# Residual per-head GELU FFN over conditioned channel mixing of permuted features

A Trainium2 kernel in raw Bass, and a series of changes to it. Each change is traced through the code, then its result is given.

The kernel splits the 1024 permuted features and 2048 tokens into 32 tiles of 128 by 512, four tiles to a feature chunk, and gathers each tile into one of eight slots of `g`. A conditioning prologue computes the softmax over eight experts and fills `mix_w` and `mix_b`. Each tile is then transposed, mixed, multiplied by the up weights as high and low parts, passed through GELU, multiplied by the down weights, added to `g` and scattered out. The tensor, scalar and vector engines run this as a software pipeline through `steps`, while Pool gathers, scatters and splits weights and the sync engine loads weights two chunks deep. Counting semaphores order every handover, and the eight PSUM banks of `ps` are assigned by `HB`, `XB`, `TB` and `YB`.

## The reference

~~~python
import numpy as np
import jax
import jax.numpy as jnp
def _softmax(x, axis=-1):
    return jax.nn.softmax(x, axis=axis)
def _gelu(x):
    return jax.nn.gelu(x, approximate=True)
def _silu(x):
    return jax.nn.silu(x)
def _sigmoid(x):
    return jax.nn.sigmoid(x)
def _layernorm(x, axis=-1, eps=1e-05):
    m = jnp.mean(x, axis=axis, keepdims=True)
    v = jnp.var(x, axis=axis, keepdims=True)
    return (x - m) / jnp.sqrt(v + eps)
def _scatter_add(tgt, idx, src, axis=0):
    return tgt.at[idx].add(src)
def _segment_sum(src, seg, n):
    return jax.ops.segment_sum(src, seg, n)
kernel_name = 'mk_adaln_ffn_d1_seqx_r4_d0a503'
def setup_inputs(seed: int=0):
    np.random.seed(seed)
    _w = jnp.asarray
    def _rec_inputs():
        import jax
        import jax.numpy as jnp
        _rk = jax.random.key(seed)
        x = -0.000125 + 0.9999 * jax.random.normal(jax.random.fold_in(_rk, 1), (32, 64, 1024), jnp.float32)
        _lenS = 64 - jax.random.randint(jax.random.fold_in(_rk, 7), (32,), 0, max(1, 64 // 4) + 1, jnp.int32)
        _lenS2 = 64 - jax.random.randint(jax.random.fold_in(_rk, 8), (32,), 0, max(1, 64 // 4) + 1, jnp.int32)
        cond_128 = 0.0061147 + 1.02565 * jax.random.normal(jax.random.fold_in(_rk, 11), (32, 128), jnp.float32)
        return (x, cond_128)
    x, cond_128 = _rec_inputs()
    def _L0_cond_setup():
        import jax, jax.numpy as jnp
        import numpy as np
        K = 8
        T = 1.0
        D_EMBD = 128
        IN_C = 64
        OUT_C = 64
        BS = 32
        H = 1024
        HID = 128
        key = jax.random.key(seed)
        ks = jax.random.split(key, 10)
        s = lambda fan_in: 1.0 / np.sqrt(fan_in)
        return {'x': jax.random.normal(ks[0], (BS, IN_C, H), dtype=jnp.float32), 'embedding': jax.random.normal(ks[1], (BS, D_EMBD), dtype=jnp.float32), 'W0': jax.random.normal(ks[2], (D_EMBD, HID), dtype=jnp.float32) * s(D_EMBD), 'b0': jnp.zeros((HID,), dtype=jnp.float32), 'W1': jax.random.normal(ks[3], (HID, HID), dtype=jnp.float32) * s(HID), 'b1': jnp.zeros((HID,), dtype=jnp.float32), 'W2': jax.random.normal(ks[4], (HID, K), dtype=jnp.float32) * s(HID), 'b2': jnp.zeros((K,), dtype=jnp.float32), 'weight': jax.random.normal(ks[5], (K, OUT_C, IN_C, 1), dtype=jnp.float32) * s(IN_C), 'bias_k': jax.random.normal(ks[6], (K, OUT_C), dtype=jnp.float32) * 0.1}
    _L0_cond_all = _L0_cond_setup()
    _L0_cond_in = {k: v for k, v in _L0_cond_all.items() if k in ('W0', 'b0', 'W1', 'b1', 'W2', 'b2', 'weight', 'bias_k')}
    del _L0_cond_all
    def _L0_ffn_setup():
        import jax, jax.numpy as jnp
        import numpy as np
        B, L, H, Dh, M = (4, 512, 16, 64, 256)
        D = H * Dh
        key = jax.random.key(seed)
        kx, ku, kd, kp = jax.random.split(key, 4)
        x = jax.random.normal(kx, (B, L, D), dtype=jnp.float32)
        up = jax.random.normal(ku, (H, Dh, M), dtype=jnp.float32)
        down = jax.random.normal(kd, (H, M, Dh), dtype=jnp.float32)
        perm = jax.random.permutation(kp, D)
        return {'x': x, 'up': up, 'down': down, 'perm': perm}
    _L0_ffn_all = _L0_ffn_setup()
    _L0_ffn_in = {k: v for k, v in _L0_ffn_all.items() if k in ('up', 'down', 'perm')}
    del _L0_ffn_all
    return {'x': x, 'cond_128': cond_128, 'L0_cond_W0': _L0_cond_in['W0'], 'L0_cond_b0': _L0_cond_in['b0'], 'L0_cond_W1': _L0_cond_in['W1'], 'L0_cond_b1': _L0_cond_in['b1'], 'L0_cond_W2': _L0_cond_in['W2'], 'L0_cond_b2': _L0_cond_in['b2'], 'L0_cond_weight': _L0_cond_in['weight'], 'L0_cond_bias_k': _L0_cond_in['bias_k'], 'L0_ffn_up': _L0_ffn_in['up'], 'L0_ffn_down': _L0_ffn_in['down'], 'L0_ffn_perm': _L0_ffn_in['perm']}
def reference(x, cond_128, L0_cond_W0, L0_cond_b0, L0_cond_W1, L0_cond_b1, L0_cond_W2, L0_cond_b2, L0_cond_weight, L0_cond_bias_k, L0_ffn_up, L0_ffn_down, L0_ffn_perm):
    import jax
    import jax.numpy as jnp
    def _L0_cond_ref(x, embedding, W0, b0, W1, b1, W2, b2, weight, bias_k):
        import jax, jax.numpy as jnp
        import numpy as np
        K = 8
        T = 1.0
        D_EMBD = 128
        IN_C = 64
        OUT_C = 64
        BS = 32
        H = 1024
        HID = 128
        h = jax.nn.gelu(embedding @ W0 + b0, approximate=False)
        h = jax.nn.gelu(h @ W1 + b1, approximate=False)
        att = jax.nn.softmax((h @ W2 + b2) / T, axis=-1)
        agg_w = jnp.einsum('bk,koi->boi', att, weight[..., 0])
        agg_b = att @ bias_k
        out = jnp.einsum('boi,bih->boh', agg_w, x) + agg_b[:, :, None]
        return out
    def _L0_ffn_ref(x, up, down, perm):
        import jax, jax.numpy as jnp
        import numpy as np
        B, L, H, Dh, M = (4, 512, 16, 64, 256)
        D = H * Dh
        b, l, Dm = x.shape
        h, d = (up.shape[0], up.shape[1])
        unperm = jnp.argsort(perm)
        t = x.reshape(b * l, Dm)
        t = t[:, perm]
        t = t.reshape(b * l, h, d)
        t = jnp.einsum('bhd,hdm->bhm', t, up)
        t = jax.nn.gelu(t, approximate=False)
        t = jnp.einsum('bhm,hmd->bhd', t, down)
        t = t.reshape(b * l, h * d)
        t = t[:, unperm]
        out = t.reshape(b, l, Dm)
        return out
    x = x + _L0_ffn_ref(_L0_cond_ref(x, cond_128, L0_cond_W0, L0_cond_b0, L0_cond_W1, L0_cond_b1, L0_cond_W2, L0_cond_b2, L0_cond_weight, L0_cond_bias_k), L0_ffn_up, L0_ffn_down, L0_ffn_perm)
    return x
_drawn_inputs = setup_inputs
def setup_inputs(seed=0):
    import zlib
    import numpy as np
    out = dict(_drawn_inputs(seed))
    spreads = {'L0_cond_b0': (0.0, 0.1), 'L0_cond_b1': (0.0, 0.1), 'L0_cond_b2': (0.0, 0.1)}
    factors = {}
    for name, (base, spread) in spreads.items():
        noise = np.random.default_rng([zlib.crc32(name.encode()), seed]).standard_normal(out[name].shape)
        drawn = base * np.exp(spread * noise) if base else spread * noise
        out[name] = jnp.asarray(drawn.astype(out[name].dtype))
    for name, factor in factors.items():
        out[name] = (out[name] * factor).astype(out[name].dtype)
    return out
~~~

## The kernel

This version passes the check below.

~~~python
import concourse.bass as bass
from concourse import mybir
from contextlib import ExitStack
B, CH, D = 32, 64, 1024
H, DH, M = 16, 64, 256
E_IN, HID, K = 128, 128, 8
P = 128
TOK = B * CH
TW = 512
QT = TOK // TW
CHUNKS = D // P
TILES = CHUNKS * QT
PAIRS = TW // P
HEADS = P // DH
MC = M // P
RING = 2 * QT
LAG = 2
OB = CH // 16
ROWS = D * QT
C_EMB = 0
C_W0 = C_EMB + B
C_W1 = C_W0 + HID
C_W2 = C_W1 + HID
C_B0 = C_W2 + K
C_B1 = C_B0 + 1
C_B2 = C_B1 + 1
C_ID = C_B2 + K
C_SEL = C_ID + P
C_COND = C_SEL + 16
C_BK = C_COND
C_WK = C_BK + OB
C_ALL = C_WK + OB * P
def adaln_ffn(nc, xt, perm, packed, up_l, down_l, out):
    f32, f32r, i32 = mybir.dt.float32, mybir.dt.float32r, mybir.dt.int32
    ALU, ACT, AX = mybir.AluOpType, mybir.ActivationFunctionType, mybir.AxisListType
    ctx = ExitStack()
    with ctx:
        def sb(name, shape, dt=f32):
            return ctx.enter_context(nc.sbuf_tensor(name, shape, dt))
        def sem(name):
            return ctx.enter_context(nc.semaphore(name))
        cond = sb("cond", [P, C_ALL])
        h1 = sb("h1", [P, B])
        h2 = sb("h2", [P, B])
        logits = sb("logits", [B, K])
        top = sb("top", [B, 1])
        neg_top = sb("neg_top", [B, 1])
        expd = sb("expd", [B, K])
        total = sb("total", [B, 1])
        inv_total = sb("inv_total", [B, 1])
        att_rep = sb("att_rep", [B, K, 16])
        att_sel = sb("att_sel", [P, B, 16])
        bias_lhs = sb("bias_lhs", [P, OB, P])
        mix_w = sb("mix_w", [P, B // 2, 2, CH])
        mix_b = sb("mix_b", [P, B, CH])
        perm_sb = sb("perm_sb", [P, CHUNKS], i32)
        idx_all = sb("idx_all", [P, CHUNKS, QT], i32)
        idx = sb("idx", [P, RING], i32)
        g = sb("g", [P, RING, TW])
        xp = sb("xp", [P, 2, TW])
        t = sb("t", [P, 2, TW])
        ts = sb("ts", [P, 2, HEADS, TW], f32r)
        hid = sb("hid", [P, 2, MC, HEADS, TW])
        up_raw = sb("up_raw", [P, 2, HEADS, M])
        up_hi = sb("up_hi", [P, 2, HEADS, M], f32r)
        up_lo = sb("up_lo", [P, 2, HEADS, M], f32r)
        dn = sb("dn", [P, 2, HEADS, MC, DH])
        ps = ctx.enter_context(nc.psum_tensor("ps", [P, 8, TW], f32))
        HB, XB, TB, YB = 0, 4, 5, 6
        s_perm, s_cond, s_experts = sem("s_perm"), sem("s_cond"), sem("s_experts")
        s_idx_all, s_idx, s_passed = sem("s_idx_all"), sem("s_idx"), sem("s_passed")
        s_zero = sem("s_zero")
        s_cmm, s_cact, s_cdve = sem("s_cmm"), sem("s_cact"), sem("s_cdve")
        s_aggw, s_aggb, s_mixw, s_mixb = sem("s_aggw"), sem("s_aggb"), sem("s_mixw"), sem("s_mixb")
        s_gathered = [sem(f"s_gathered{r}") for r in range(RING)]
        s_scattered = [sem(f"s_scattered{r}") for r in range(RING)]
        s_up = [sem(f"s_up{r}") for r in range(2)]
        s_dn = [sem(f"s_dn{r}") for r in range(2)]
        s_up_hi, s_up_split = sem("s_up_hi"), sem("s_up_split")
        s_trans, s_xp = sem("s_trans"), sem("s_xp")
        s_mix, s_t = sem("s_mix"), sem("s_t")
        s_hi, s_lo = sem("s_hi"), sem("s_lo")
        s_upped, s_gelu = sem("s_upped"), sem("s_gelu")
        s_down, s_final = sem("s_down"), sem("s_final")
        def steps(eng, step):
            for r in range(-3, 1):
                step(0, r)
            with eng.Fori(0, TILES - 2 * RING + 1, RING) as base:
                for r in range(1, RING + 1):
                    step(base, r)
            for r in range(1, RING):
                step(TILES - RING, r)
        def exists(base, r):
            return not isinstance(base, int) or 0 <= base + r < TILES
        block = ctx.enter_context(nc.Block())
        @block.sync
        def _(sp):
            sp.dma_start(perm_sb[:, :], perm).then_inc(s_perm, 16)
            sp.dma_start(cond[:, 0:C_COND], packed[:, 0:C_COND]).then_inc(s_cond, 16)
            def load(up_row, down_row, r):
                for half in range(2):
                    sp.dma_start(up_raw[half * DH:(half + 1) * DH, r, :, :].rearrange("p e m -> p (e m)"),
                                 up_l[bass.ds(up_row, DH), :]).then_inc(s_up[r], 16)
                sp.dma_start(dn[:, r, :, :, :].rearrange("p e c d -> p (e c d)"),
                             down_l[bass.ds(down_row, P), :]).then_inc(s_dn[r], 16)
            sp.dma_start(cond[:, C_COND:C_ALL], packed[:, C_COND:C_ALL]).then_inc(s_experts, 16)
            for r in range(2):
                load(r * DH, r * P, r)
            with sp.Fori(2, CHUNKS - 1, 2) as chunk:
                for r in range(2):
                    sp.wait_ge(s_down, (chunk + (r - 1)) * QT)
                    load((chunk + r) * DH, (chunk + r) * P, r)
        @block.gpsimd
        def _(pool):
            nc.gpsimd.memset(mix_w[:, :, :, :], 0.0).then_inc(s_zero, 1)
            pool.wait_ge(s_idx_all, QT)
            nc.gpsimd.tensor_copy(idx[:, :], idx_all[:, 0:2, :].rearrange("p c q -> p (c q)")).then_inc(s_idx, 1)
            pool.wait_ge(s_idx, 1)
            def gather(r):
                pool.indirect_dma_start(out=g[:, r, :], out_offset=None, in_=xt,
                                        in_offset=bass.IndirectOffsetOnAxis(ap=idx[:, r:r + 1], axis=0),
                                        ).then_inc(s_gathered[r], 16)
            def split(base, c):
                r = c % 2
                pool.wait_ge(s_up[r], (base + c - r) * 16 + 32)
                if not isinstance(base, int) or base + c >= 2:
                    pool.wait_ge(s_upped, (base + (c - 1)) * QT * MC)
                    pool.sem_inc(s_passed, 1)
                nc.gpsimd.tensor_copy(up_hi[:, r, :, :], up_raw[:, r, :, :]).then_inc(s_up_hi, 1)
                pool.wait_ge(s_up_hi, base + c + 1)
                nc.gpsimd.tensor_tensor(up_lo[:, r, :, :], up_raw[:, r, :, :], up_hi[:, r, :, :].bitcast(f32),
                                        ALU.subtract).then_inc(s_up_split, 1)
            for r in range(RING):
                gather(r)
            split(0, 0)
            split(0, 1)
            def scatter(base, r):
                slot = r % RING
                pool.wait_ge(s_final, base + r + 1)
                pool.sem_inc(s_passed, 1)
                pool.indirect_dma_start(out=out,
                                        out_offset=bass.IndirectOffsetOnAxis(ap=idx[:, slot:slot + 1], axis=0),
                                        in_=g[:, slot, :], in_offset=None).then_inc(s_scattered[slot], 16)
            def refill(base, r):
                pool.wait_ge(s_scattered[r], base * (16 // RING) + 16)
                nc.gpsimd.tensor_copy(idx[:, r:r + 1], idx_flat[:, bass.ds(base + (RING + r), 1)]).then_inc(s_idx, 1)
                pool.wait_ge(s_idx, base + (r + 2))
                pool.sem_inc(s_passed, 1)
                gather(r)
            idx_flat = idx_all[:, :, :].rearrange("p c q -> p (c q)")
            for r in range(LAG):
                scatter(0, r)
            with pool.Fori(0, TILES - 2 * RING + 1, RING) as base:
                for r in range(RING):
                    scatter(base, r + LAG)
                    refill(base, r)
                    if r % QT == 1:
                        split(base // QT, 2 + r // QT)
            for r in range(LAG, RING):
                scatter(TILES - RING, r)
            for r in range(RING):
                pool.wait_ge(s_scattered[r], (TILES // RING) * 16)
        @block.scalar
        def _(act):
            b0, b1 = cond[:, C_B0:C_B0 + 1], cond[:, C_B1:C_B1 + 1]
            act.wait_ge(s_cmm, 1)
            nc.scalar.activation(h1[:, :], ps[:, YB, 0:B], ACT.Gelu, bias=b0).then_inc(s_cact, 1)
            act.wait_ge(s_cmm, 2)
            nc.scalar.activation(h2[:, :], ps[:, YB, 64:64 + B], ACT.Gelu, bias=b1).then_inc(s_cact, 1)
            act.wait_ge(s_cdve, 2)
            nc.scalar.activation(expd[:, :], logits[:, :], ACT.Exp, bias=neg_top[:, :],
                                 accum_out=total[:, :]).then_inc(s_cact, 1)
            act.wait_ge(s_zero, 1)
            act.wait_ge(s_aggw, 1)
            nc.scalar.activation(mix_w[DH:P, :, 1, :].rearrange("p a (n o) -> p n a o", n=OB),
                                 ps[DH:P, 0:OB, :].rearrange("p n (a h o) -> p n a h o", h=2, o=16)[:, :, :, 1, :],
                                 ACT.Copy).then_inc(s_mixw, 1)
            act.wait_ge(s_aggb, 1)
            nc.scalar.activation(mix_b[:, :, CH // 2:CH].rearrange("p b (n o) -> p n b o", o=16),
                                 ps[:, OB // 2:OB, :].rearrange("p n (b o) -> p n b o", o=16),
                                 ACT.Copy).then_inc(s_mixb, 1)
            def hi(base, r, e):
                if not exists(base, r):
                    return
                act.wait_ge(s_t, base + r + 1)
                if not isinstance(base, int) or base + r >= 2:
                    act.wait_ge(s_upped, (base + (r - 1)) * MC)
                rows = slice(e * DH, (e + 1) * DH)
                nc.scalar.activation(ts[rows, r % 2, e, :], t[rows, r % 2, :], ACT.Copy).then_inc(s_hi, 1)
            def gelu(base, r, c):
                if not exists(base, r):
                    return
                act.wait_ge(s_upped, (base + r) * MC + c + 1)
                if not isinstance(base, int) or base + r >= 2:
                    act.wait_ge(s_down, (base + (r - 1)))
                nc.scalar.activation(hid[:, r % 2, c, :, :], ps[:, HB + 2 * c:HB + 2 * c + 2, :],
                                     ACT.Gelu).then_inc(s_gelu, 1)
            def step(base, r):
                hi(base, r + 2, 1)
                gelu(base, r + 1, 1)
                hi(base, r + 3, 0)
                gelu(base, r + 2, 0)
            steps(act, step)
        @block.vector
        def _(dve):
            dve.wait_ge(s_perm, 16)
            for q in range(QT):
                nc.vector.tensor_scalar(idx_all[:, :, q], perm_sb[:, :], QT, q, ALU.mult, ALU.add).then_inc(s_idx_all, 1)
            dve.wait_ge(s_cmm, 3)
            nc.vector.tensor_tensor(logits[:, :], ps[0:B, YB, 128:128 + K], cond[0:B, C_B2:C_B2 + K],
                                    ALU.add).then_inc(s_cdve, 1)
            dve.wait_ge(s_cdve, 1)
            nc.vector.tensor_reduce(neg_top[:, :], logits[:, :], AX.X, ALU.max, negate=True).then_inc(s_cdve, 1)
            dve.wait_ge(s_cact, 3)
            nc.vector.reciprocal(inv_total[:, :], total[:, :]).then_inc(s_cdve, 1)
            dve.wait_ge(s_cdve, 3)
            nc.vector.tensor_scalar(att_rep[:, :, :], expd[:, :].rearrange("p (k a) -> p k a", a=1).broadcast_to((B, K, 16)),
                                    inv_total[:, :], None, ALU.mult).then_inc(s_cdve, 1)
            dve.wait_ge(s_experts, 16)
            nc.vector.tensor_copy(bias_lhs[:, :, :],
                                  cond[:, C_BK:C_BK + OB].rearrange("p (n a) -> p n a", a=1).broadcast_to((P, OB, P))).then_inc(s_cdve, 1)
            dve.wait_ge(s_cmm, 4)
            nc.vector.tensor_tensor(att_sel[:, :, :],
                                    ps[:, YB, 192:192 + B].rearrange("p (b a) -> p b a", a=1).broadcast_to((P, B, 16)),
                                    cond[:, C_SEL:C_SEL + 16].rearrange("p (a o) -> p a o", a=1).broadcast_to((P, B, 16)),
                                    ALU.mult).then_inc(s_cdve, 1)
            dve.wait_ge(s_zero, 1)
            dve.wait_ge(s_aggw, 1)
            nc.vector.tensor_copy(mix_w[0:DH, :, 0, :].rearrange("p a (n o) -> p n a o", n=OB),
                                  ps[0:DH, 0:OB, :].rearrange("p n (a h o) -> p n a h o", h=2, o=16)[:, :, :, 0, :]
                                  ).then_inc(s_mixw, 1)
            dve.wait_ge(s_aggb, 1)
            nc.vector.tensor_copy(mix_b[:, :, 0:CH // 2].rearrange("p b (n o) -> p n b o", o=16),
                                  ps[:, 0:OB // 2, :].rearrange("p n (b o) -> p n b o", o=16)
                                  ).then_inc(s_mixb, 1)
            def take_xp(base, r):
                if not exists(base, r):
                    return
                dve.wait_ge(s_trans, base + r + 1)
                if not isinstance(base, int) or base + r >= 2:
                    dve.wait_ge(s_mix, base + (r - 1))
                nc.vector.tensor_copy(xp[:, r % 2, :], ps[:, XB, :]).then_inc(s_xp, 1)
            def take_t(base, r):
                if not exists(base, r):
                    return
                q = r % QT
                if isinstance(base, int) and base + r == 0:
                    dve.wait_ge(s_mixb, 2)
                dve.wait_ge(s_mix, base + r + 1)
                if not isinstance(base, int) or base + r >= 2:
                    dve.wait_ge(s_hi, (base + (r - 1)) * HEADS)
                bq = B // QT
                nc.vector.tensor_tensor(t[:, r % 2, :], ps[:, TB, :],
                                        mix_b[:, q * bq:(q + 1) * bq, :].rearrange("p b o -> p (b o)"),
                                        ALU.add).then_inc(s_t, 1)
            def lo(base, r, e):
                if not exists(base, r):
                    return
                dve.wait_ge(s_hi, (base + r) * HEADS + e + 1)
                rows = slice(e * DH, (e + 1) * DH)
                other = slice((1 - e) * DH, (2 - e) * DH)
                nc.vector.tensor_tensor(ts[other, r % 2, e, :], t[rows, r % 2, :], ts[rows, r % 2, e, :].bitcast(f32),
                                        ALU.subtract).then_inc(s_lo, 1)
            def final(base, r):
                if not exists(base, r):
                    return
                dve.wait_ge(s_down, base + r + 1)
                nc.vector.tensor_tensor(g[:, r % RING, :], ps[:, YB + r % 2, :], g[:, r % RING, :],
                                        ALU.add).then_inc(s_final, 1)
            def step(base, r):
                final(base, r)
                take_xp(base, r + 3)
                lo(base, r + 2, 1)
                take_t(base, r + 3)
                lo(base, r + 3, 0)
            steps(dve, step)
        @block.tensor
        def _(pe):
            ident = cond[:, C_ID:C_ID + P]
            pe.wait_ge(s_cond, 16)
            nc.tensor.matmul(ps[:, YB, 0:B], cond[:, C_W0:C_W0 + HID], cond[:, C_EMB:C_EMB + B],
                             start=True, stop=True).then_inc(s_cmm, 1)
            pe.wait_ge(s_cact, 1)
            nc.tensor.matmul(ps[:, YB, 64:64 + B], cond[:, C_W1:C_W1 + HID], h1[:, :],
                             start=True, stop=True).then_inc(s_cmm, 1)
            pe.wait_ge(s_cact, 2)
            nc.tensor.matmul(ps[0:B, YB, 128:128 + K], h2[:, :], cond[:, C_W2:C_W2 + K],
                             start=True, stop=True).then_inc(s_cmm, 1)
            pe.wait_ge(s_cdve, 4)
            nc.tensor.matmul(ps[:, YB, 192:192 + B], att_rep[:, :, :].rearrange("p k a -> p (k a)"),
                             cond[0:B, C_ID:C_ID + B], start=True, stop=True).then_inc(s_cmm, 1)
            pe.wait_ge(s_experts, 16)
            pe.wait_ge(s_cdve, 6)
            rhs = att_sel[:, :, :].rearrange("p b o -> p (b o)")
            for n in range(OB):
                last = nc.tensor.matmul(ps[:, n, :], cond[:, C_WK + n * P:C_WK + (n + 1) * P], rhs,
                                        start=True, stop=True)
            last.then_inc(s_aggw, 1)
            pe.wait_ge(s_mixw, 2)
            for n in range(OB):
                last = nc.tensor.matmul(ps[:, n, :], bias_lhs[:, n, :], rhs, start=True, stop=True)
            last.then_inc(s_aggb, 1)
            def trans(base, r):
                if not exists(base, r):
                    return
                slot = r % RING
                pe.wait_ge(s_gathered[slot], (base + (r - slot)) * (16 // RING) + 16)
                if not isinstance(base, int) or base + r >= 1:
                    pe.wait_ge(s_xp, base + r)
                for a in range(PAIRS):
                    last = nc.tensor.transpose(ps[:, XB, a * P:(a + 1) * P], g[:, slot, a * P:(a + 1) * P], ident)
                last.then_inc(s_trans, 1)
            def mix(base, r):
                if not exists(base, r):
                    return
                pe.wait_ge(s_xp, base + r + 1)
                if not isinstance(base, int) or base + r >= 1:
                    pe.wait_ge(s_t, base + r)
                for a in range(PAIRS):
                    pair = (r % QT) * PAIRS + a
                    last = nc.tensor.matmul(ps[:, TB, a * P:(a + 1) * P], xp[:, r % 2, a * P:(a + 1) * P],
                                            mix_w[:, pair, :, :].rearrange("p h o -> p (h o)"),
                                            start=True, stop=True)
                last.then_inc(s_mix, 1)
            def up(base, r, c):
                if not exists(base, r):
                    return
                w = (r % RING) // QT
                if c == 0:
                    pe.wait_ge(s_lo, (base + r + 1) * HEADS)
                    if r % QT == 0:
                        pe.wait_ge(s_up_split, (base // QT) + (r // QT + 1))
                if not isinstance(base, int) or base + r >= 1:
                    pe.wait_ge(s_gelu, (base + (r - 1)) * MC + c + 1)
                for e in range(HEADS):
                    for n, wt in enumerate((up_hi, up_lo)):
                        last = nc.tensor.matmul(ps[:, HB + 2 * c + e, :], wt[:, w, e, c * P:(c + 1) * P],
                                                ts[:, r % 2, e, :], start=(n == 0), stop=(n == 1))
                last.then_inc(s_upped, 1)
            def down(base, r, c):
                if not exists(base, r):
                    return
                slot = r % RING
                w = slot // QT
                if c == 0:
                    if r % QT == 0:
                        pe.wait_ge(s_dn[w], (base + (r - slot)) * (16 // RING) + 16)
                    if not isinstance(base, int) or base + r >= 2:
                        pe.wait_ge(s_final, base + (r - 1))
                pe.wait_ge(s_gelu, (base + r) * MC + c + 1)
                for e in range(HEADS):
                    last = nc.tensor.matmul(ps[e * DH:(e + 1) * DH, YB + r % 2, :], dn[:, w, e, c, :],
                                            hid[:, r % 2, c, e, :], start=(c == 0), stop=(c == MC - 1))
                if c == MC - 1:
                    last.then_inc(s_down, 1)
            def step(base, r):
                down(base, r, 1)
                trans(base, r + 3)
                up(base, r + 1, 1)
                down(base, r + 1, 0)
                if exists(base, r + 3) and isinstance(base, int) and base + r + 3 == 0:
                    pe.wait_ge(s_mixw, 2)
                mix(base, r + 3)
                if exists(base, r + 2) and isinstance(base, int) and base + r + 2 == 0:
                    pe.wait_ge(s_mixb, 2)
                up(base, r + 2, 0)
            steps(pe, step)
def kernel(**inputs):
    import numpy as np
    import concourse.bacc as bacc
    from concourse import mybir as mb
    from concourse.bass_utils import run_bass_kernel_spmd
    a = {name: np.asarray(v) for name, v in inputs.items()}
    xt = np.ascontiguousarray(a["x"].reshape(TOK, D).T).reshape(ROWS, TW)
    perm = np.ascontiguousarray(a["L0_ffn_perm"].reshape(CHUNKS, P).T)
    bcast = lambda v: np.broadcast_to(v, (P,) + v.shape)
    experts = a["L0_cond_weight"].reshape(K, OB, 16, CH).transpose(0, 2, 1, 3).reshape(P, OB, 1, CH)
    bias_k = a["L0_cond_bias_k"].reshape(K, OB, 16).transpose(0, 2, 1).reshape(P, OB)
    packed = np.concatenate([
        a["cond_128"].T, a["L0_cond_W0"], a["L0_cond_W1"], a["L0_cond_W2"],
        a["L0_cond_b0"].reshape(P, 1), a["L0_cond_b1"].reshape(P, 1), bcast(a["L0_cond_b2"]),
        np.eye(P, dtype=np.float32), np.tile(np.eye(16, dtype=np.float32), (K, 1)),
        bias_k, np.broadcast_to(experts, (P, OB, 2, CH)).reshape(P, OB * P),
    ], axis=1)
    up_l = np.ascontiguousarray(a["L0_ffn_up"].reshape(CHUNKS, HEADS, DH, M).transpose(0, 2, 1, 3)).reshape(CHUNKS * DH, HEADS * M)
    down_l = np.ascontiguousarray(a["L0_ffn_down"].reshape(CHUNKS, HEADS, MC, P, DH).transpose(0, 3, 1, 2, 4)).reshape(CHUNKS * P, HEADS * MC * DH)
    nc = bacc.Bacc("TRN2", target_bir_lowering=False, num_devices=1)
    arrays, args = {}, []
    for name, v in (("xt", xt), ("perm", perm), ("packed", packed), ("up_l", up_l), ("down_l", down_l)):
        arrays[name] = v
        args.append(nc.dram_tensor(name, v.shape, mb.dt.from_np(v.dtype), kind="ExternalInput").ap())
    out = nc.dram_tensor("out", (ROWS, TW), mb.dt.float32, kind="ExternalOutput").ap()
    adaln_ffn(nc, *args, out)
    r = run_bass_kernel_spmd(nc, [arrays], core_ids=[0])
    got = r.results[0]["out"]
    return np.ascontiguousarray(got.reshape(D, TOK).T).reshape(B, CH, D)
~~~

## The check

Each version is built for the chip and then run in the instruction-level simulator with its race detector on. The run must end, and the outputs must be finite and agree with the reference within bounds. A version can fail by a data race (a PSUM bank conflict among them), a semaphore race, a deadlock, NaN or inf, wrong values, a read of memory that it has not written, or a refusal by the build. The simulator fills memory that was never written with NaN and refuses most reads of bytes that still belong to an earlier tile.

## Change 1, to the kernel above

~~~diff
--- before.py
+++ after.py
@@ -68,7 +68,7 @@
         ps = ctx.enter_context(nc.psum_tensor("ps", [P, 8, TW], f32))
         HB, XB, TB, YB = 0, 4, 5, 6
         s_perm, s_cond, s_experts = sem("s_perm"), sem("s_cond"), sem("s_experts")
-        s_idx_all, s_idx, s_passed = sem("s_idx_all"), sem("s_idx"), sem("s_passed")
+        s_idx_all, s_idx = sem("s_idx_all"), sem("s_idx")
         s_zero = sem("s_zero")
         s_cmm, s_cact, s_cdve = sem("s_cmm"), sem("s_cact"), sem("s_cdve")
         s_aggw, s_aggb, s_mixw, s_mixb = sem("s_aggw"), sem("s_aggb"), sem("s_mixw"), sem("s_mixb")
@@ -83,12 +83,12 @@
         s_upped, s_gelu = sem("s_upped"), sem("s_gelu")
         s_down, s_final = sem("s_down"), sem("s_final")
         def steps(eng, step):
-            for r in range(-3, 1):
+            for r in range(-3, 0):
                 step(0, r)
             with eng.Fori(0, TILES - 2 * RING + 1, RING) as base:
-                for r in range(1, RING + 1):
+                for r in range(RING):
                     step(base, r)
-            for r in range(1, RING):
+            for r in range(RING):
                 step(TILES - RING, r)
         def exists(base, r):
             return not isinstance(base, int) or 0 <= base + r < TILES
@@ -97,19 +97,20 @@
         def _(sp):
             sp.dma_start(perm_sb[:, :], perm).then_inc(s_perm, 16)
             sp.dma_start(cond[:, 0:C_COND], packed[:, 0:C_COND]).then_inc(s_cond, 16)
-            def load(up_row, down_row, r):
+            def load(chunk, r):
                 for half in range(2):
                     sp.dma_start(up_raw[half * DH:(half + 1) * DH, r, :, :].rearrange("p e m -> p (e m)"),
-                                 up_l[bass.ds(up_row, DH), :]).then_inc(s_up[r], 16)
+                                 up_l[bass.ds(chunk * DH, DH), :]).then_inc(s_up[r], 16)
                 sp.dma_start(dn[:, r, :, :, :].rearrange("p e c d -> p (e c d)"),
-                             down_l[bass.ds(down_row, P), :]).then_inc(s_dn[r], 16)
+                             down_l[bass.ds(chunk * P, P), :]).then_inc(s_dn[r], 16)
             sp.dma_start(cond[:, C_COND:C_ALL], packed[:, C_COND:C_ALL]).then_inc(s_experts, 16)
             for r in range(2):
-                load(r * DH, r * P, r)
+                load(r, r)
             with sp.Fori(2, CHUNKS - 1, 2) as chunk:
                 for r in range(2):
+                    sp.wait_ge(s_up_split, chunk + (r - 1))
                     sp.wait_ge(s_down, (chunk + (r - 1)) * QT)
-                    load((chunk + r) * DH, (chunk + r) * P, r)
+                    load(chunk + r, r)
         @block.gpsimd
         def _(pool):
             nc.gpsimd.memset(mix_w[:, :, :, :], 0.0).then_inc(s_zero, 1)
@@ -125,7 +126,6 @@
                 pool.wait_ge(s_up[r], (base + c - r) * 16 + 32)
                 if not isinstance(base, int) or base + c >= 2:
                     pool.wait_ge(s_upped, (base + (c - 1)) * QT * MC)
-                    pool.sem_inc(s_passed, 1)
                 nc.gpsimd.tensor_copy(up_hi[:, r, :, :], up_raw[:, r, :, :]).then_inc(s_up_hi, 1)
                 pool.wait_ge(s_up_hi, base + c + 1)
                 nc.gpsimd.tensor_tensor(up_lo[:, r, :, :], up_raw[:, r, :, :], up_hi[:, r, :, :].bitcast(f32),
@@ -137,7 +137,6 @@
             def scatter(base, r):
                 slot = r % RING
                 pool.wait_ge(s_final, base + r + 1)
-                pool.sem_inc(s_passed, 1)
                 pool.indirect_dma_start(out=out,
                                         out_offset=bass.IndirectOffsetOnAxis(ap=idx[:, slot:slot + 1], axis=0),
                                         in_=g[:, slot, :], in_offset=None).then_inc(s_scattered[slot], 16)
@@ -145,7 +144,6 @@
                 pool.wait_ge(s_scattered[r], base * (16 // RING) + 16)
                 nc.gpsimd.tensor_copy(idx[:, r:r + 1], idx_flat[:, bass.ds(base + (RING + r), 1)]).then_inc(s_idx, 1)
                 pool.wait_ge(s_idx, base + (r + 2))
-                pool.sem_inc(s_passed, 1)
                 gather(r)
             idx_flat = idx_all[:, :, :].rearrange("p c q -> p (c q)")
             for r in range(LAG):
~~~

The change removes the `s_passed` semaphore and its increments, rolls step 0 into the `Fori` of `steps`, and makes `load` compute its rows from `chunk` after an added `s_up_split` wait. Two things are to be checked: whether each wait in `scatter`, `refill` and `split` orders the instruction after it with no `s_passed` increment between, and whether `steps` visits each tile once with every semaphore target reachable.

Every printed use of `s_passed` is an increment, so no wait loses its source. In `scatter`, `pool.wait_ge(s_final, base + r + 1)` now stands directly before the indirect DMA; the Trainium skill (DMA: Bandwidth & Descriptors) places such a wait on the issuing sequencer, before dispatch. `refill` waits for `s_scattered[r]` at `base * 2 + 16` before rewriting `idx[:, r:r + 1]`, then for `s_idx` at `base + r + 2` (one initial copy plus `base + r + 1` refills) before `gather(r)`. `split` of chunk k, for k from 2 on, waits for (k - 1) * 8 `s_upped` counts, two per tile, before rewriting `up_hi`. Each writer keeps its wait.

`steps` runs -3 to -1, then bases 0, 8 and 16 with `r` 0 to 7, then 24 to 31: 35 steps, each once. At base 0, `r` 0, tile 1's `gelu` and `down` wait for `s_down` and `s_final` at 0, which is already met.

In `load`, chunk k starts at rows 64k and 128k, at most 448 and 896. Its new wait needs `s_up_split` at k - 1, the split of chunk k - 2, whose data was loaded earlier. The largest target is 6 of 8.

Verdict: it passes the check.

Result: the version passed the check.

## Change 2, on top of change 1

~~~diff
--- before.py
+++ after.py
@@ -97,20 +97,21 @@
         def _(sp):
             sp.dma_start(perm_sb[:, :], perm).then_inc(s_perm, 16)
             sp.dma_start(cond[:, 0:C_COND], packed[:, 0:C_COND]).then_inc(s_cond, 16)
-            def load(chunk, r):
+            def load(up_row, down_row, r):
                 for half in range(2):
                     sp.dma_start(up_raw[half * DH:(half + 1) * DH, r, :, :].rearrange("p e m -> p (e m)"),
-                                 up_l[bass.ds(chunk * DH, DH), :]).then_inc(s_up[r], 16)
+                                 up_l[bass.ds(up_row, DH), :]).then_inc(s_up[r], 16)
                 sp.dma_start(dn[:, r, :, :, :].rearrange("p e c d -> p (e c d)"),
-                             down_l[bass.ds(chunk * P, P), :]).then_inc(s_dn[r], 16)
+                             down_l[bass.ds(down_row, P), :]).then_inc(s_dn[r], 16)
             sp.dma_start(cond[:, C_COND:C_ALL], packed[:, C_COND:C_ALL]).then_inc(s_experts, 16)
             for r in range(2):
-                load(r, r)
+                load(r * DH, r * P, r)
             with sp.Fori(2, CHUNKS - 1, 2) as chunk:
                 for r in range(2):
+                    up_row, down_row = sp.snap((chunk + r) * DH), sp.snap((chunk + r) * P)
                     sp.wait_ge(s_up_split, chunk + (r - 1))
                     sp.wait_ge(s_down, (chunk + (r - 1)) * QT)
-                    load(chunk + r, r)
+                    load(up_row, down_row, r)
         @block.gpsimd
         def _(pool):
             nc.gpsimd.memset(mix_w[:, :, :, :], 0.0).then_inc(s_zero, 1)
@@ -118,6 +119,7 @@
             nc.gpsimd.tensor_copy(idx[:, :], idx_all[:, 0:2, :].rearrange("p c q -> p (c q)")).then_inc(s_idx, 1)
             pool.wait_ge(s_idx, 1)
             def gather(r):
+                pool.wait_ge(s_idx_all, QT)
                 pool.indirect_dma_start(out=g[:, r, :], out_offset=None, in_=xt,
                                         in_offset=bass.IndirectOffsetOnAxis(ap=idx[:, r:r + 1], axis=0),
                                         ).then_inc(s_gathered[r], 16)
@@ -137,11 +139,13 @@
             def scatter(base, r):
                 slot = r % RING
                 pool.wait_ge(s_final, base + r + 1)
+                pool.wait_ge(s_idx_all, QT)
                 pool.indirect_dma_start(out=out,
                                         out_offset=bass.IndirectOffsetOnAxis(ap=idx[:, slot:slot + 1], axis=0),
                                         in_=g[:, slot, :], in_offset=None).then_inc(s_scattered[slot], 16)
             def refill(base, r):
                 pool.wait_ge(s_scattered[r], base * (16 // RING) + 16)
+                pool.wait_ge(s_idx_all, QT)
                 nc.gpsimd.tensor_copy(idx[:, r:r + 1], idx_flat[:, bass.ds(base + (RING + r), 1)]).then_inc(s_idx, 1)
                 pool.wait_ge(s_idx, base + (r + 2))
                 gather(r)
~~~

The change computes the row offsets of `load` with `sp.snap` ahead of the loop's waits, and adds waits on `s_idx_all` in `gather`, `scatter` and `refill`. Two things are to be checked: whether `up_row` and `down_row` hold the rows of `chunk + r` when each `load` issues, and whether the added `s_idx_all` waits are always satisfiable and leave the `s_final`, `s_scattered` and `s_idx` waits in force.

The loop `sp.Fori(2, CHUNKS - 1, 2)` gives `chunk` 2, 4 and 6. Each trip evaluates `sp.snap((chunk + r) * DH)` and `sp.snap((chunk + r) * P)` in its body for `r` 0 and 1, and `chunk` keeps its value until the trip ends. The two waits that follow write no row value, and the pair for `r` 1 is taken after `load` for `r` 0 has issued. Chunk 2 therefore reads rows 128 and 256, and chunk 7 reads 448 and 896. With 64 and 128 rows these end at 512 and 1024, the heights of `up_l` and `down_l`. Each load gets the rows of `chunk + r`.

`s_idx_all` receives one increment from each of the vector engine's first four `tensor_scalar` instructions, which need only `s_perm`. Pool already waits for `QT`, which is 4, before its first copy into `idx`, and the count never falls. Every added wait is met when it is reached.

They add to what stood there: `scatter` still waits for `s_final` at `base + r + 1`, and `refill` still waits for `s_scattered[r]` before its copy and `s_idx` before `gather(r)`.

Verdict: it passes the check.

Result: the version passed the check.

## Change 3, to the kernel above

~~~diff
--- before.py
+++ after.py
@@ -83,15 +83,19 @@
         s_upped, s_gelu = sem("s_upped"), sem("s_gelu")
         s_down, s_final = sem("s_down"), sem("s_final")
         def steps(eng, step):
-            for r in range(-3, 1):
+            for r in range(-3, 0):
                 step(0, r)
             with eng.Fori(0, TILES - 2 * RING + 1, RING) as base:
-                for r in range(1, RING + 1):
+                for r in range(RING):
                     step(base, r)
-            for r in range(1, RING):
+            for r in range(RING):
                 step(TILES - RING, r)
         def exists(base, r):
             return not isinstance(base, int) or 0 <= base + r < TILES
+        def first(base, r):
+            return r if isinstance(base, int) and base == 0 else None
+        agg_w = ps[:, YB, :].rearrange("p (n a h o) -> p n a h o", n=OB, h=2, o=16)
+        agg_b = ps[:, YB + 1, :].rearrange("p (n b o) -> p n b o", n=OB, o=16)
         block = ctx.enter_context(nc.Block())
         @block.sync
         def _(sp):
@@ -132,7 +136,8 @@
                                         ALU.subtract).then_inc(s_up_split, 1)
             for r in range(RING):
                 gather(r)
-            split(0, 0)
+                if r == 3:
+                    split(0, 0)
             split(0, 1)
             def scatter(base, r):
                 slot = r % RING
~~~

The change rolls step 0 into the `Fori` of `steps`, defines `first`, `agg_w` and `agg_b` without using them, and issues `split(0, 0)` after the fourth initial `gather`. Two things are to be checked: whether the rolled pass at `base` 0 covers its tiles once with waits that the `exists` and `isinstance` guards keep correct, and whether `split(0, 0)` waits on nothing that needs the later gathers.

The static steps before the loop are now -3 to -1, the `Fori` covers bases 0, 8 and 16 with `r` 0 to 7, and the tail covers 24 to 31, so steps -3 to 31 each occur once. In a dynamic trip `exists` is always true; its tiles run from 0 to 26, all below 32. The dynamic guards also emit waits that a static step 0 omits: `gelu(base, 1, 1)` waits for `s_down` at `base + 0`, and `down(base, 1, 0)` for `s_final` at `base + 0`. At base 0 both targets are 0 and met. At base 8 both are 8, which covers tile 7, the previous user of `hid` slot 1 and of bank `YB + 1`. The one-time waits on `s_mixw` and `s_mixb` fall in steps -3 and -2, still static.

`split(0, 0)` waits for `s_up[0]` at 32, two weight DMAs that the sync engine issues with no wait before them, then for `s_up_hi` at 1 from its own copy. Its `s_upped` wait applies only from chunk 2. Gathers 4 to 7 follow it and feed `trans` from step 1 on. The unused views `agg_w` and `agg_b` divide 512 evenly, with `a` 4 and `b` 8.

Verdict: it passes the check.

Result: the version passed the check.

## Change 4, on top of change 2

~~~diff
--- before.py
+++ after.py
@@ -178,8 +178,8 @@
                                  ps[DH:P, 0:OB, :].rearrange("p n (a h o) -> p n a h o", h=2, o=16)[:, :, :, 1, :],
                                  ACT.Copy).then_inc(s_mixw, 1)
             act.wait_ge(s_aggb, 1)
-            nc.scalar.activation(mix_b[:, :, CH // 2:CH].rearrange("p b (n o) -> p n b o", o=16),
-                                 ps[:, OB // 2:OB, :].rearrange("p n (b o) -> p n b o", o=16),
+            nc.scalar.activation(mix_b[:, B // 2:B, :].rearrange("p b (n o) -> p n b o", n=OB),
+                                 ps[:, 0:OB, :].rearrange("p n (b o) -> p n b o", o=16)[:, :, B // 2:B, :],
                                  ACT.Copy).then_inc(s_mixb, 1)
             def hi(base, r, e):
                 if not exists(base, r):
@@ -232,8 +232,8 @@
                                   ps[0:DH, 0:OB, :].rearrange("p n (a h o) -> p n a h o", h=2, o=16)[:, :, :, 0, :]
                                   ).then_inc(s_mixw, 1)
             dve.wait_ge(s_aggb, 1)
-            nc.vector.tensor_copy(mix_b[:, :, 0:CH // 2].rearrange("p b (n o) -> p n b o", o=16),
-                                  ps[:, 0:OB // 2, :].rearrange("p n (b o) -> p n b o", o=16)
+            nc.vector.tensor_copy(mix_b[:, 0:B // 2, :].rearrange("p b (n o) -> p n b o", n=OB),
+                                  ps[:, 0:OB, :].rearrange("p n (b o) -> p n b o", o=16)[:, :, 0:B // 2, :]
                                   ).then_inc(s_mixb, 1)
             def take_xp(base, r):
                 if not exists(base, r):
~~~

The change divides the copy of `ps` into `mix_b` between the scalar and vector engines by batch half, where it was divided by channel half. Two things are to be checked: whether the two engines' reads of `ps` banks 0 to `OB - 1` after `s_aggb` keep off the same bank and quadrant at one time, and whether the two copies together fill every element of `mix_b` with its own batch and channel.

The tensor engine writes four bias matmuls into `ps[:, n, :]`, banks 0 to 3, and the last posts `s_aggb`. The vector copy then reads batches 0 to 15, columns 0 to 255 of all four banks on 128 partitions. The scalar copy reads batches 16 to 31, columns 256 to 511 of the same banks and partitions. Both start on `s_aggb` at 1. The chain through `s_mixw` and `s_aggb` puts the scalar read after the vector engine's earlier `mix_w` copy, but the vector `mix_b` copy itself begins only on `s_aggb`, and its `s_mixb` increment is awaited by the tensor and vector engines. The two reads are concurrent from bank 0 onward. In the version it starts from, they used banks 0 to 1 and 2 to 3. The Trainium skill (PSUM — Partial Sum Buffer) counts two reading engines on one bank and quadrant as a collision, disjoint columns included, with corrupted data.

The fill is otherwise complete: element (n, b, o) goes to batch b, channel 16n + o, and the halves 0 to 15 and 16 to 31 cover all 32 batches. The fault is the shared banks, a data race.

Verdict: it fails with a data race.

Result: the version failed with a data race.

~~~text
PsumBankConflict: PSUM bank conflict (core 0): Activation READ(ps) and the earlier DVE READ(ps) both use PSUM bank 0, partitions 0-31, and nothing orders them: the earlier instruction is DVE instruction #12 and engine Activation is only synchronized with DVE instructions through #11. Two engines may not access one 2048-byte PSUM bank within the same 32-partition quadrant at the same time, reads included and whether or not their bytes overlap (here partitions 0-127 on DVE and 0-127 on Activation): the bank is one single-ported RAM per partition and the hardware does not arbitrate. On trn2 the NEFF runs to completion and NRT reports TRAINIUM_NC_ERROR_TYPE_PSUM_COLLISION (NRT_EXEC_COMPLETED_WITH_ERR, code 1004), a colliding read can return corrupted data and a colliding Activation or DVE write is mostly dropped; measured for every pairing of a PE write, an Activation read or write and a DVE read or write in one block, clean across quadrants and across banks. Order the two with a semaphore wait, or put them on different banks. (neuron-cc's scheduler fences such pairs, in a pass concourse does not run; Tile serializes the accesses to each PSUM bank.)
[cut]
~~~
